# A change to a kernel

A Trainium2 kernel in Tile for eight cores. Each change is traced through the code before it is run; then its result is given, and at the end why.

## The inputs

From the reference program:

~~~python
kernel_name = 'mk_sandwich_d1_jaxref_r4_3aec03'
~~~

The reference program's inputs, by name, type and shape, before any split over the cores:

~~~text
L0_attn_x: bfloat16 [8, 512, 512]
L0_attn_W_DKV: bfloat16 [512, 128]
L0_attn_b_DKV: bfloat16 [128]
L0_attn_W_DQ: bfloat16 [512, 128]
L0_attn_b_DQ: bfloat16 [128]
L0_attn_W_UK: bfloat16 [128, 512]
L0_attn_b_UK: bfloat16 [512]
L0_attn_W_UV: bfloat16 [128, 512]
L0_attn_b_UV: bfloat16 [512]
L0_attn_W_UQ: bfloat16 [128, 512]
L0_attn_b_UQ: bfloat16 [512]
L0_attn_W_KR: bfloat16 [512, 32]
L0_attn_b_KR: bfloat16 [32]
L0_attn_W_QR: bfloat16 [512, 32]
L0_attn_b_QR: bfloat16 [32]
L0_attn_W_O: bfloat16 [512, 512]
L0_attn_b_O: bfloat16 [512]
L0_ffn_router_weight: bfloat16 [16, 512]
L0_ffn_e_bias: bfloat16 [16]
L0_ffn_w_up: bfloat16 [16, 512, 256]
L0_ffn_w_down: bfloat16 [16, 256, 512]
L0_ffn_shared_up: bfloat16 [512, 1024]
L0_ffn_shared_down: bfloat16 [1024, 512]
~~~

## The kernel

This version passes the check below.

~~~python
import math
import numpy as np
import concourse.bass as bass
from concourse import mybir
F32 = mybir.dt.float32
BF16 = mybir.dt.bfloat16
F16 = mybir.dt.float16
I32 = mybir.dt.int32
U32 = mybir.dt.uint32
ACT = mybir.ActivationFunctionType
ALU = mybir.AluOpType
AX = mybir.AxisListType
MESH = ("core_a", "core_b", "hbm")
def input_shard_spec():
    return {"L0_attn_x": (MESH, None, None)}
def _rope_table():
    pos = np.arange(512, dtype=np.float32)[:, None]
    div = np.exp(np.arange(0, 32, 2, dtype=np.float32) * np.float32(-math.log(10000.0) / 32))
    pe = np.zeros((512, 32), dtype=np.float32)
    pe[:, 0::2] = np.sin(pos * div)
    pe[:, 1::2] = np.cos(pos * div)
    return pe
def kernel(tc, ins, outs):
    nc = tc.nc
    out = outs[0]
    g = {k[3:]: v for k, v in ins.items()}
    x = g["attn_x"]
    import ml_dtypes
    ident_np = np.eye(128, dtype=np.float32)
    identf_d = nc.inline_tensor(ident_np, name="identf")
    identb_d = nc.inline_tensor(ident_np.astype(ml_dtypes.bfloat16), name="identb")
    pe_np = np.tile(_rope_table().T, (4, 1)).astype(np.float32)
    pe_np[32:96] = 0.0
    pe_d = nc.inline_tensor(pe_np, name="pet")
    i16 = np.arange(16, dtype=np.float32)
    consts = np.concatenate([i16[:4], i16, 32 * i16 + 1, 480 - 32 * i16, np.ones(16)])
    iot_d = nc.inline_tensor(np.tile(consts[None], (128, 1)).astype(np.float32), name="iotas")
    slot_d = nc.inline_tensor(np.tile(np.arange(1, 1025)[None], (128, 1)).astype(np.float16), name="slots")
    tri_d = nc.inline_tensor(np.triu(np.ones((128, 128)), 1).astype(ml_dtypes.bfloat16), name="tri")
    from contextlib import ExitStack
    es = ExitStack()
    with es:
        W = es.enter_context(tc.sbuf_pool(name="W", bufs=1))
        S = es.enter_context(tc.sbuf_pool(name="S", bufs=1))
        R = es.enter_context(tc.sbuf_pool(name="R", bufs=2))
        R1 = es.enter_context(tc.sbuf_pool(name="R1", bufs=1))
        PS = es.enter_context(tc.psum_pool(name="PS", bufs=2))
        PA = es.enter_context(tc.psum_pool(name="PA", bufs=4))
        xs = ExitStack()
        X = xs.enter_context(tc.sbuf_pool(name="X", bufs=1))
        ats = ExitStack()
        A = ats.enter_context(tc.sbuf_pool(name="A", bufs=1))
        Q = ats.enter_context(tc.sbuf_pool(name="Q", bufs=3))
        def big(dt=F32):
            return PS.tile([128, 1024], dt, name="big")
        def acc(dt=F32):
            return PA.tile([128, 512], dt, name="acc")
        nc.scalar.preload_act_table_set("natural_log_exp_and_others")
        xt = X.tile([128, 4, 512], BF16, name="xt")
        xv = x[:, :, :].rearrange("b (t p) d -> p (b t) d", p=128)
        identb = W.tile([128, 128], BF16, name="identb_s")
        nc.gpsimd.dma_start(out=identb[:], in_=identb_d[:, :])
        for t in range(4):
            (nc.sync, nc.scalar)[t % 2].dma_start(out=xt[:, t, :], in_=xv[:, t, :])
        def wload(name, kt, n, eng, pool=None):
            t = (pool or W).tile([128, kt, n], BF16, name="w_" + name)
            eng.dma_start(out=t[:], in_=g[name][:, :].rearrange("(k p) n -> p k n", p=128))
            return t
        wkr0 = wload("attn_W_KR", 4, 32, nc.sync, A)
        wqr0 = wload("attn_W_QR", 4, 32, nc.sync, A)
        wdkv = wload("attn_W_DKV", 4, 128, nc.scalar, A)
        wdq = wload("attn_W_DQ", 4, 128, nc.sync, A)
        NB = 24
        bias_rows = A.tile([NB, 128], BF16, name="bias_rows")
        nc.vector.memset(bias_rows[:], 0.0)
        for r0, nm in ((20, "attn_b_DKV"), (21, "attn_b_DQ")):
            nc.gpsimd.dma_start(out=bias_rows[r0:r0 + 1, :], in_=g[nm][:].unsqueeze(0))
        for r0, nm in ((22, "attn_b_KR"), (23, "attn_b_QR")):
            nc.gpsimd.dma_start(
                out=bias_rows[r0:r0 + 1, :].rearrange("o (j c) -> o j c", c=32),
                in_=g[nm][:].unsqueeze(0).unsqueeze(0).broadcast_to([1, 4, 32]),
            )
        for r0, nm in ((0, "attn_b_UK"), (8, "attn_b_UQ")):
            nc.gpsimd.dma_start(out=bias_rows[r0:r0 + 8, 32:96], in_=g[nm][:].rearrange("(r c) -> r c", c=64))
        nc.gpsimd.dma_start(out=bias_rows[16:20, :], in_=g["attn_b_UV"][:].rearrange("(r c) -> r c", c=128))
        wukp = A.tile([128, 8, 128], BF16, name="wukp")
        wuqp = A.tile([128, 8, 128], BF16, name="wuqp")
        for w_, nm in ((wukp, "attn_W_UK"), (wuqp, "attn_W_UQ")):
            nc.gpsimd.memset(w_[:], 0.0)
            w0 = wload(nm, 1, 512, nc.scalar, A)
            nc.gpsimd.tensor_copy(w_[:, :, 32:96], w0[:, 0, :].rearrange("p (i c) -> p i c", c=64))
        pet = A.tile([128, 512], F32, name="pet_s")
        nc.sync.dma_start(out=pet[:], in_=pe_d[:, :])
        wuv = wload("attn_W_UV", 1, 512, nc.sync, A)
        wo = wload("attn_W_O", 4, 512, nc.sync, X)
        bo = X.tile([1, 512], BF16, name="bo")
        nc.gpsimd.dma_start(out=bo[:], in_=g["attn_b_O"][:].unsqueeze(0))
        rw = A.tile([16, 512], BF16, name="rw")
        nc.gpsimd.dma_start(out=rw[:], in_=g["ffn_router_weight"][:, :])
        eb = W.tile([128, 16], BF16, name="eb")
        nc.gpsimd.dma_start(out=eb[:], in_=g["ffn_e_bias"][:].unsqueeze(0).broadcast_to([128, 16]))
        iot = W.tile([128, 68], F32, name="iot")
        nc.gpsimd.dma_start(out=iot[:], in_=iot_d[:, :])
        slots = W.tile([128, 1024], F16, name="slots")
        nc.gpsimd.dma_start(out=slots[:], in_=slot_d[:, :])
        tri = W.tile([128, 128], BF16, name="tri_s")
        nc.gpsimd.dma_start(out=tri[:], in_=tri_d[:, :])
        identf = W.tile([128, 128], F32, name="identf_s")
        nc.gpsimd.dma_start(out=identf[:], in_=identf_d[:, :])
        wsu = wload("ffn_shared_up", 4, 1024, nc.sync)
        wsd = wload("ffn_shared_down", 8, 512, nc.sync)
        wall = W.tile([128, 16, 2048], BF16, name="wall")
        for e in range(16):
            nc.sync.dma_start(out=wall[:, e, 0:1024].rearrange("p (k i) -> p k i", k=4), in_=g["ffn_w_up"][e, :, :].rearrange("(k p) i -> p k i", p=128))
            nc.sync.dma_start(out=wall[:, e, 1024:2048].rearrange("p (k h) -> p k h", k=2), in_=g["ffn_w_down"][e, :, :].rearrange("(k p) h -> p k h", p=128))
        ones_row = W.tile([1, 128], BF16, name="ones_row")
        nc.vector.memset(ones_row[:], 1.0)
        onesb = W.tile([128, 128], BF16, name="onesb")
        nc.vector.memset(onesb[:], 1.0)
        onesf = W.tile([128, 1], F32, name="onesf")
        nc.vector.memset(onesf[:], 1.0)
        epsT = W.tile([128, 1], F32, name="epsT")
        nc.vector.memset(epsT[:], 1e-5)
        wkr = A.tile([128, 4, 4, 32], BF16, name="wkr")
        wqr = A.tile([128, 4, 4, 32], BF16, name="wqr")
        nc.vector.tensor_copy(wkr[:], wkr0[:].unsqueeze(2).broadcast_to([128, 4, 4, 32]))
        nc.vector.tensor_copy(wqr[:], wqr0[:].unsqueeze(2).broadcast_to([128, 4, 4, 32]))
        def ln_coef(mv, n, tag):
            rs = R.tile([128, n], F32, name="rs" + tag)
            nc.scalar.activation(rs[:], mv[:, :, 1], ACT.Ln, bias=epsT[:], scale=1.0)
            nc.scalar.activation(rs[:], rs[:], ACT.Exp, scale=-0.5)
            nm = R.tile([128, n], F32, name="nm" + tag)
            nc.vector.scalar_tensor_tensor(nm[:], mv[:, :, 0], -1.0, rs[:], ALU.mult, ALU.mult)
            return rs, nm
        def stats(mv, i, src, tag):
            st = R.tile([128, 6], F32, name="st" + tag)
            nc.vector.bn_stats(st[:], src)
            nc.vector.bn_aggr(mv[:, i, :], st[:])
        xnT = A.tile([128, 4, 512], BF16, name="xnT")
        for t in range(4):
            mv = R.tile([128, 1, 2], F32, name="mva")
            stats(mv, 0, xt[:, t, :], "a")
            rs, nm = ln_coef(mv, 1, "a")
            xn = Q.tile([128, 512], BF16, name="xn")
            nc.vector.tensor_scalar(xn[:], xt[:, t, :], rs[:], nm[:], ALU.mult, ALU.add)
            pt = acc(BF16)
            for k in range(4):
                nc.tensor.transpose(pt[:, 128 * k:128 * k + 128], xn[:, 128 * k:128 * k + 128], identb[:])
            nc.scalar.copy(xnT[:, :, 128 * t:128 * t + 128], pt[:].rearrange("p (k c) -> p k c", k=4))
        pb = acc()
        nc.tensor.matmul(pb[:, 0:NB], lhsT=bias_rows[:], rhs=identb[0:NB, 0:NB], start=True, stop=True)
        bcol = W.tile([128, NB], F32, name="bcol")
        nc.vector.tensor_copy(bcol[:], pb[:, 0:NB])
        kr = A.tile([128, 512], BF16, name="kr")
        qr = A.tile([128, 512], BF16, name="qr")
        kS = A.tile([128, 8, 512], BF16, name="kS")
        qS = A.tile([128, 8, 512], BF16, name="qS")
        for w, dst, bi in ((wkr, kr, 22), (wqr, qr, 23)):
            p = acc()
            for k in range(4):
                nc.tensor.matmul(p[:], lhsT=w[:, k].rearrange("p j c -> p (j c)"), rhs=xnT[:, k, :], start=(k == 0), stop=(k == 3))
            nc.vector.scalar_tensor_tensor(dst[:], p[:], bcol[:, bi:bi + 1], pet[:], ALU.add, ALU.mult)
        ckv = A.tile([128, 512], BF16, name="ckv")
        cq = A.tile([128, 512], BF16, name="cq")
        for w, dst, bi in ((wdkv, ckv, 20), (wdq, cq, 21)):
            p = acc()
            for k in range(4):
                nc.tensor.matmul(p[:], lhsT=w[:, k, :], rhs=xnT[:, k, :], start=(k == 0), stop=(k == 3))
            nc.scalar.activation(dst[:], p[:], ACT.Identity, bias=bcol[:, bi:bi + 1])
        def kq(pi):
            for w, src, dst, b0, rp in ((wukp, ckv, kS, 0, kr), (wuqp, cq, qS, 8, qr)):
                p = acc()
                nc.tensor.matmul(p[:], lhsT=w[:, pi, :], rhs=src[:], start=True, stop=True)
                nc.vector.scalar_tensor_tensor(dst[:, pi, :], p[:], bcol[:, b0 + pi:b0 + pi + 1], rp[:], ALU.add, ALU.add)
        vA = [A.tile([128, 16, 33], BF16, name=f"v{i}") for i in range(4)]
        def vproj(kt):
            p = acc()
            nc.tensor.matmul(p[:], lhsT=ckv[:, 128 * kt:128 * kt + 128], rhs=wuv[:, 0, :], start=True, stop=True)
            nc.vector.tensor_copy(vA[kt][:, :, 0:32], p[:].rearrange("p (h c) -> p h c", c=32))
            nc.vector.memset(vA[kt][:, :, 32:33], 1.0)
        isq = 1.0 / math.sqrt(32.0)
        ctxT = [X.tile([128, 512], BF16, name=f"ctx{i}") for i in range(4)]
        rall = S.tile([128, 64], F32, name="rall")
        def finish_ctx(av, hg, half):
            a3 = av[:, 0:264].rearrange("p (q c) -> p q c", c=33)
            rc = rall[:, 32 * half + 8 * hg:32 * half + 8 * hg + 8]
            nc.vector.reciprocal(rc, a3[:, :, 32])
            cn = Q.tile([128, 2, 128], BF16, name="cn")
            nc.vector.tensor_tensor(
                cn[:].rearrange("p q (h c) -> p (q h) c", c=32), a3[:, :, 0:32],
                rc.unsqueeze(2).broadcast_to([128, 8, 32]), ALU.mult)
            yield
            pt = acc(BF16)
            for q in range(2):
                nc.tensor.transpose(pt[:, 128 * q:128 * q + 128], cn[:, q, :], identb[:])
            nc.vector.tensor_scalar(ctxT[hg][:, 256 * half:256 * half + 256], pt[:, 0:256], bcol[:, 16 + hg:17 + hg], None, ALU.add)
        def scores(i):
            half, pi, kp = i // 16, (i % 16) // 2, i % 2
            sc = big()
            for kk in range(2):
                kt = 2 * kp + kk
                for j in range(2):
                    nc.tensor.matmul(
                        sc[:, 512 * j + 256 * kk:512 * j + 256 * kk + 256],
                        lhsT=kS[64 * j:64 * j + 64, pi, 128 * kt:128 * kt + 128],
                        rhs=qS[64 * j:64 * j + 64, pi, 256 * half:256 * half + 256],
                        start=True, stop=True, tile_position=(64 * j, 0))
            P = Q.tile([128, 1024], BF16, name="P")
            nc.scalar.activation(P[:], sc[:], ACT.Exp, scale=isq)
            return P
        def values(i, P, av):
            pi, kp = (i % 16) // 2, i % 2
            hg, pr_ = pi // 2, pi % 2
            for kk in range(2):
                kt = 2 * kp + kk
                for j in range(2):
                    hl = 2 * pr_ + j
                    for q in range(2):
                        c0 = 33 * (4 * q + hl)
                        b0 = 512 * j + 256 * kk + 128 * q
                        nc.tensor.matmul(
                            av[:, c0:c0 + 33], lhsT=P[:, b0:b0 + 128], rhs=vA[kt][:, 4 * hg + hl, :],
                            start=(pr_ == 0 and kt == 0 and j == 0 and q == 0),
                            stop=(pr_ == 1 and kt == 3 and j == 1 and q == 1))
        def attn_max(hg, half):
            av = acc()
            for hl in range(4):
                pi, j = 2 * hg + hl // 2, hl % 2
                for q in range(2):
                    t = 2 * half + q
                    sc = acc()
                    nc.tensor.matmul(sc[:], lhsT=qS[64 * j:64 * j + 64, pi, 128 * t:128 * t + 128],
                                     rhs=kS[64 * j:64 * j + 64, pi, :], start=True, stop=True, tile_position=(64 * j, 0))
                    nb = Q.tile([128, 1], F32, name="nb")
                    nc.vector.tensor_reduce(nb[:], sc[:], AX.X, ALU.max)
                    nc.vector.tensor_scalar(nb[:], nb[:], -isq, None, ALU.mult)
                    P = Q.tile([128, 1024], BF16, name="P")
                    nc.scalar.activation(P[:, 0:512], sc[:], ACT.Exp, scale=isq, bias=nb[:])
                    pt = acc(BF16)
                    for kt in range(4):
                        nc.tensor.transpose(pt[:, 128 * kt:128 * kt + 128], P[:, 128 * kt:128 * kt + 128], identb[:])
                    PT = Q.tile([128, 512], BF16, name="xn")
                    nc.vector.tensor_copy(PT[:], pt[:])
                    c0 = 33 * (4 * q + hl)
                    for kt in range(4):
                        nc.tensor.matmul(av[:, c0:c0 + 33], lhsT=PT[:, 128 * kt:128 * kt + 128], rhs=vA[kt][:, 4 * hg + hl, :],
                                         start=(hl == 0 and q == 0 and kt == 0), stop=(hl == 3 and q == 1 and kt == 3))
            for _ in finish_ctx(av, hg, half):
                pass
        zr = S.tile([128, 4, 512], F32, name="zr")
        nmz = S.tile([128, 4], F32, name="nmz")
        xnTb = S.tile([128, 4, 512], BF16, name="xnTb")
        xn2b = S.tile([128, 4, 512], BF16, name="xn2b")
        D = [None, None]
        s8 = [S.tile([128, 2, 8], F32, name=f"s8{i}") for i in range(2)]
        w12 = [S.tile([128, 2, 2], F32, name=f"w12{i}") for i in range(2)]
        ems = [S.tile([128, 2, 16], F32, name=f"em{i}") for i in range(2)]
        ens = [S.tile([128, 2, 16], F32, name=f"en{i}") for i in range(2)]
        cwrs = [S.tile([128, 2, 16], F32, name=f"cwr{i}") for i in range(2)]
        ecs = [S.tile([1, 16], I32, name=f"ecs{i}") for i in range(2)]
        rwT = W.tile([128, 4, 16], BF16, name="rwT")
        def router_weights():
            pr = acc()
            for k in range(4):
                nc.tensor.matmul(pr[:, 16 * k:16 * k + 16], lhsT=rw[:, 128 * k:128 * k + 128], rhs=identb[0:16, 0:16], start=True, stop=True)
            nc.vector.tensor_copy(rwT[:].rearrange("p k e -> p (k e)"), pr[:, 0:64])
        los_of = {}
        def post_attn(half):
            t0 = 2 * half
            late = half == 1
            mv = R.tile([128, 2, 2], F32, name="mvb")
            ps = []
            for i in range(2):
                t = t0 + i
                p = acc()
                for k in range(4):
                    nc.tensor.matmul(p[:], lhsT=ctxT[k][:, 128 * t:128 * t + 128], rhs=wo[:, k, :], start=(k == 0), stop=False)
                    if k == 1 and not late:
                        yield
                nc.tensor.matmul(p[:], lhsT=ones_row[:], rhs=bo[:], start=False, stop=True)
                if not late:
                    stats(mv, i, p[:], "b")
                ps.append(p)
                yield
            if late:
                for i in range(2):
                    stats(mv, i, ps[i][:], "b")
            rs, nm = ln_coef(mv, 2, "b")
            nc.vector.tensor_copy(nmz[:, t0:t0 + 2], nm[:])
            yield
            if not late:
                yield
            mv = R.tile([128, 2, 2], F32, name="mvc")
            for i in range(2):
                t = t0 + i
                nc.vector.scalar_tensor_tensor(zr[:, t, :], ps[i][:], rs[:, i:i + 1], xt[:, t, :], ALU.mult, ALU.add)
                if i == 0 and not late:
                    yield
            for i in range(2):
                stats(mv, i, zr[:, t0 + i, :], "c")
            yield
            rs, nm = ln_coef(mv, 2, "c")
            yield
            if not late:
                yield
            los = []
            xns = []
            for i in range(2):
                t = t0 + i
                if late:
                    nc.scalar.activation(xn2b[:, t, :], zr[:, t, :], ACT.Identity, scale=rs[:, i:i + 1], bias=nm[:, i:i + 1])
                xn2 = R.tile([128, 512], F32, name="xn2")
                nc.vector.tensor_scalar(xn2[:], zr[:, t, :], rs[:, i:i + 1], nm[:, i:i + 1], ALU.mult, ALU.add)
                xns.append(xn2)
                if not late:
                    nc.gpsimd.tensor_copy(xn2b[:, t, :], xn2[:])
            if not late:
                yield
            for i in range(2):
                t = t0 + i
                xn2 = xns[i]
                lo = R.tile([128, 512], BF16, name="lo")
                nc.vector.tensor_tensor(lo[:], xn2[:], xn2b[:, t, :], ALU.subtract)
                los.append(lo)
            los_of[half] = los
        def logits(half):
            t0 = 2 * half
            late = half == 1
            los = los_of[half]
            xloT = R1.tile([128, 4, 256], BF16, name="xloT")
            for part in range(2):
                pts = []
                for i in range(2):
                    t = t0 + i
                    src = los[i][:] if part else xn2b[:, t, :]
                    pt = acc(BF16)
                    pts.append(pt)
                    for k in range(4):
                        nc.tensor.transpose(pt[:, 128 * k:128 * k + 128], src[:, 128 * k:128 * k + 128], identb[:])
                for i, pt in enumerate(pts):
                    t = t0 + i
                    dst = xloT[:, :, 128 * i:128 * i + 128] if part else xnTb[:, :, 128 * t:128 * t + 128]
                    pv = pt[:].rearrange("p (k c) -> p k c", k=4)
                    nc.scalar.copy(dst, pv)
                yield
            pl = acc()
            for i in range(2):
                for part in range(2):
                    for k in range(4):
                        src = xloT[:, k, 128 * i:128 * i + 128] if part else xnTb[:, k, 128 * (t0 + i):128 * (t0 + i) + 128]
                        nc.tensor.matmul(pl[:, 16 * i:16 * i + 16], lhsT=src, rhs=rwT[:, k, :],
                                         start=(i == 0 and part == 0 and k == 0), stop=(i == 1 and part == 1 and k == 3))
            yield
            en = ens[half]
            nc.scalar.activation(en[:].rearrange("p i e -> p (i e)"), pl[:, 0:32], ACT.Exp, scale=-1.0)
        def route(half):
            en = ens[half]
            sg = R.tile([128, 2, 16], F32, name="sg")
            nc.vector.tensor_scalar(en[:], en[:], 1.0, None, ALU.add)
            nc.vector.reciprocal(sg[:], en[:])
            sb = R.tile([128, 8, 4], F32, name="sb")
            nc.vector.tensor_tensor(sb[:].rearrange("p (i g) e -> p i (g e)", i=2), sg[:], eb[:].unsqueeze(1).broadcast_to([128, 2, 16]), ALU.add)
            yield
            s6 = R.tile([128, 8, 6], F32, name="s6")
            nc.vector.tensor_tensor(s6[:, :, 0:3], sb[:, :, 0:3], sb[:, :, 1:4], ALU.add)
            nc.vector.tensor_tensor(s6[:, :, 3:5], sb[:, :, 0:2], sb[:, :, 2:4], ALU.add)
            nc.vector.tensor_tensor(s6[:, :, 5:6], sb[:, :, 0:1], sb[:, :, 3:4], ALU.add)
            gs = R.tile([128, 2, 8], F32, name="gs")
            nc.vector.memset(gs[:, :, 4:8], -1e30)
            nc.vector.tensor_reduce(gs[:, :, 0:4], s6[:].rearrange("p (i g) c -> p i g c", i=2), AX.X, ALU.max)
            gi = R.tile([128, 2, 8], U32, name="gi")
            ei = R.tile([128, 2, 8], U32, name="ei")
            gx = R.tile([128, 2, 8], F32, name="gx")
            gm = R.tile([128, 2, 4], F32, name="gm")
            g2 = R.tile([128, 2, 4], F32, name="g2")
            ms = R.tile([128, 2, 16], F32, name="ms")
            em = ems[half]
            e2 = R.tile([128, 2, 16], F32, name="e2")
            def top2(vals, idx, io, n, hot, hot2):
                for i in range(2):
                    nc.vector.max(gx[:, i, :], vals[:, i, :])
                    nc.vector.max_index(idx[:, i, :], gx[:, i, :], vals[:, i, :])
                idf = R.tile([128, 2, 2], F32, name="idf")
                nc.vector.tensor_copy(idf[:], idx[:, :, 0:2])
                iob = io.unsqueeze(1).broadcast_to([128, 2, n])
                nc.vector.tensor_tensor(hot[:], iob, idf[:, :, 0:1].broadcast_to([128, 2, n]), ALU.is_equal)
                nc.vector.tensor_tensor(hot2[:], iob, idf[:, :, 1:2].broadcast_to([128, 2, n]), ALU.is_equal)
                nc.vector.tensor_tensor(hot[:], hot[:], hot2[:], ALU.add)
            yield
            top2(gs, gi, iot[:, 0:4], 4, gm, g2)
            nc.vector.tensor_tensor(ms[:].rearrange("p i (g e) -> p (i g) e", e=4), sb[:],
                                    gm[:].rearrange("p i g -> p (i g)").unsqueeze(2).broadcast_to([128, 8, 4]), ALU.mult)
            top2(ms, ei, iot[:, 4:20], 16, em, e2)
            yield
            wg = R.tile([128, 2, 16], F32, name="wg")
            nc.vector.tensor_tensor(wg[:], em[:], sg[:], ALU.mult)
            ws = R.tile([128, 2], F32, name="ws")
            nc.vector.tensor_reduce(ws[:], wg[:], AX.X, ALU.add)
            nc.vector.tensor_scalar(ws[:], ws[:], 1e-20, None, ALU.add)
            nc.vector.reciprocal(ws[:], ws[:])
            cwr = cwrs[half]
            nc.vector.tensor_tensor(cwr[:], wg[:], ws[:].unsqueeze(2).broadcast_to([128, 2, 16]), ALU.mult)
            nc.vector.tensor_scalar(cwr[:], cwr[:], 1e-18, None, ALU.max)
            nc.scalar.activation(cwr[:], cwr[:], ACT.Ln)
            nc.scalar.activation(cwr[:], cwr[:], ACT.Exp, scale=0.5)
            yield
            emb = R.tile([128, 2, 16], BF16, name="emb")
            nc.vector.tensor_copy(emb[:], em[:])
            pd = acc()
            nc.tensor.matmul(pd[:, 32:48], lhsT=onesb[:], rhs=emb[:, 0, :], start=True, stop=False)
            nc.tensor.matmul(pd[:, 32:48], lhsT=onesb[:], rhs=emb[:, 1, :], start=False, stop=False)
            nc.tensor.matmul(pd[:, 0:16], lhsT=tri[:], rhs=emb[:, 0, :], start=False, stop=False)
            nc.tensor.matmul(pd[:, 16:32], lhsT=tri[:], rhs=emb[:, 1, :], start=False, stop=False)
            nc.tensor.matmul(pd[:, 16:32], lhsT=onesb[:], rhs=emb[:, 0, :], start=False, stop=True)
            pos = R.tile([128, 2, 16], F32, name="pos")
            nc.vector.tensor_copy(pos[:].rearrange("p i e -> p (i e)"), pd[:, 0:32])
            nn = R.tile([128, 16], F32, name="nn")
            nc.vector.tensor_scalar(nn[:], pd[:, 32:48], 1.0 / 32, -0.515625, ALU.mult, ALU.add)
            nc.vector.tensor_scalar(nn[:], nn[:], 12582912.0, None, ALU.add)
            nc.vector.tensor_scalar(nn[:], nn[:], 12582912.0, 0.0, ALU.subtract, ALU.max)
            oc = R.tile([128, 16], F32, name="oc")
            nc.vector.tensor_tensor_scan(oc[:], iot[:, 52:68], nn[:], 0.0, ALU.mult, ALU.add)
            yield
            dl = R.tile([128, 16], F32, name="dl")
            nc.vector.tensor_tensor(dl[:], oc[:], nn[:], ALU.subtract)
            nc.vector.scalar_tensor_tensor(dl[:], dl[:], 32.0, iot[:, 36:52], ALU.mult, ALU.add)
            gp = R.tile([128, 2, 16], F32, name="gp")
            nc.vector.scalar_tensor_tensor(gp[:], pos[:], 31.5, dl[:].unsqueeze(1).broadcast_to([128, 2, 16]), ALU.is_ge, ALU.mult)
            sm = R.tile([128, 2, 16], F32, name="sm")
            nc.vector.tensor_tensor(sm[:], pos[:], iot[:, 20:36].unsqueeze(1).broadcast_to([128, 2, 16]), ALU.add)
            nc.vector.tensor_tensor(sm[:], sm[:], gp[:], ALU.add)
            nc.vector.tensor_tensor(sm[:], sm[:], em[:], ALU.mult)
            s8h, w12h = s8[half], w12[half]
            for i in range(2):
                nc.vector.max(s8h[:, i, :], sm[:, i, :])
            le = R1.tile([1, 16, 16], F32, name="le")
            nc.vector.tensor_tensor(le[:], oc[0:1, :].unsqueeze(1).broadcast_to([1, 16, 16]),
                                    iot[0:1, 4:20].unsqueeze(2).broadcast_to([1, 16, 16]), ALU.is_le)
            ef = R.tile([1, 16], F32, name="ef")
            nc.vector.tensor_reduce(ef[:], le[:], AX.X, ALU.add)
            nc.vector.tensor_scalar(ecs[half][:], ef[:], 15.0, None, ALU.min)
            yield
            yield
            wq = R.tile([128, 16], F32, name="wq")
            for i in range(2):
                for j in range(2):
                    nc.vector.scalar_tensor_tensor(wq[:], sm[:, i, :], s8h[:, i, j:j + 1], cwr[:, i, :], ALU.is_equal, ALU.mult, accum_out=w12h[:, i, j:j + 1])
            D[half] = R1.tile([128, 2, 1024], BF16, name="D")
            for i in range(2):
                D2 = R1.tile([128, 1024], BF16, name="D2")
                nc.vector.tensor_scalar(D[half][:, i, :], slots[:], s8h[:, i, 0:1], w12h[:, i, 0:1], ALU.is_equal, ALU.mult)
                nc.vector.tensor_scalar(D2[:], slots[:], s8h[:, i, 1:2], w12h[:, i, 1:2], ALU.is_equal, ALU.mult)
                nc.vector.tensor_tensor(D[half][:, i, :], D[half][:, i, :], D2[:], ALU.add)
        def loop():
            kq(0)
            kq(1)
            vproj(0)
            fillers = []
            Ps = {0: scores(0), 1: scores(1)}
            for i in range(32):
                half, pi, kp = i // 16, (i % 16) // 2, i % 2
                if pi % 2 == 0 and kp == 0:
                    av = acc()
                if i == 0:
                    for kt in range(1, 4):
                        vproj(kt)
                    router_weights()
                values(i, Ps.pop(i), av)
                if i + 2 < 32:
                    Ps[i + 2] = scores(i + 2)
                if half == 0 and kp == 0 and pi + 2 < 8:
                    kq(pi + 2)
                for f in list(fillers):
                    if next(f, 0) is not None and f in fillers:
                        fillers.remove(f)
                if pi % 2 == 1 and kp == 1:
                    f = finish_ctx(av, pi // 2, half)
                    next(f)
                    fillers.insert(0, f)
                    if pi == 7 and half == 0:
                        in_range(0)
                        fillers.append(post_attn(0))
                yield
            for f in fillers:
                for _ in f:
                    pass
        def in_range(half):
            okr = R.tile([128, 32], F32, name="okr")
            rh = rall[:, 32 * half:32 * half + 32]
            nc.vector.tensor_scalar(okr[:], rh, 1e-30, None, ALU.is_ge)
            nc.vector.scalar_tensor_tensor(okr[:], rh, 1e20, okr[:], ALU.is_le, ALU.mult, accum_out=okc[:, half:half + 1])
        okc = S.tile([128, 2], F32, name="okc")
        for f in loop():
            pass
        in_range(1)
        pf = acc()
        nc.tensor.matmul(pf[0:1, 0:1], lhsT=okc[:, 0:1], rhs=onesf[:, 0:1], start=True, stop=False)
        nc.tensor.matmul(pf[0:1, 0:1], lhsT=okc[:, 1:2], rhs=onesf[:, 0:1], start=False, stop=True)
        flag = S.tile([1, 1], I32, name="flag")
        nc.vector.tensor_scalar(flag[:], pf[0:1, 0:1], 8191.5, None, ALU.is_lt)
        rv = nc.values_load(flag[:], min_val=0, max_val=1)
        with tc.If(rv != 0, preferred_fallthrough_block=False):
            for half in range(2):
                for hg in range(4):
                    attn_max(hg, half)
            for _ in post_attn(0):
                pass
        ats.close()
        def drain(*gens):
            gens = list(gens)
            while gens:
                for f in list(gens):
                    if next(f, 0) is not None:
                        gens.remove(f)
        gB = post_attn(1)
        next(gB)
        next(gB)
        lg = logits(0)
        drain(lg)
        with tc.high_priority():
            drain(route(0))
        drain(gB)
        xs.close()
        M = es.enter_context(tc.sbuf_pool(name="M", bufs=1))
        M2 = es.enter_context(tc.sbuf_pool(name="M2", bufs=2))
        NR = 15
        RG = es.enter_context(tc.sbuf_pool(name="RG", bufs=NR))
        ring = {}
        queue = []
        def pump(limit):
            while queue and len(ring) < limit:
                half, c = queue.pop(0)
                ev = nc.sync.value_load(ecs[half][0:1, c:c + 1], min_val=0, max_val=15)
                r = RG.tile([128, 2048], BF16, name="ring")
                nc.sync.dma_start(out=r[:], in_=wall[:, bass.ds(ev, 1), :].rearrange("p o f -> p (o f)"))
                ring[half, c] = r
        def wchunk(half, ch):
            return wall[:, ch, :] if ch < 16 else ring[half, ch - 16][:]
        def shared_up(half, ash):
            for m in range(4):
                p = acc()
                for mm in range(2):
                    for k in range(4):
                        c0 = 128 * (2 * m + mm)
                        nc.tensor.matmul(p[:, 256 * mm:256 * mm + 256], lhsT=wsu[:, k, c0:c0 + 128],
                                         rhs=xnTb[:, k, 256 * half:256 * half + 256], start=(k == 0), stop=(k == 3))
                r = M2.tile([128, 512], BF16, name="r")
                nc.scalar.activation(r[:], p[:], ACT.Relu)
                nc.scalar.activation(ash[:, 2 * m:2 * m + 2, :].rearrange("p m n -> p (m n)"), r[:], ACT.Square)
                yield
        def shared_down(ash, accum):
            for i in range(2):
                for m in range(8):
                    nc.tensor.matmul(accum[:, 512 * i:512 * i + 512], lhsT=ash[:, m, 128 * i:128 * i + 128], rhs=wsd[:, m, :], start=(m == 0), stop=False)
                yield
        def moe(half, accum):
            DwT = M.tile([128, 8, 256], BF16, name="DwT")
            xgs = {}
            def dispatch(sh):
                xg = xgs[sh] = M2.tile([128, 4, 512], BF16, name="xg")
                for k in range(4):
                    p = acc()
                    for i in range(2):
                        nc.tensor.matmul(p[:], lhsT=xn2b[:, 2 * half + i, 128 * k:128 * k + 128], rhs=D[half][:, i, 512 * sh:512 * sh + 512], start=(i == 0), stop=(i == 1))
                    if k < 3:
                        nc.scalar.copy(xg[:, k, :], p[:])
                    else:
                        nc.vector.tensor_copy(xg[:, k, :], p[:])
            dispatch(0)
            yield
            dispatch(1)
            yield
            for sp in range(4):
                pt = acc(BF16)
                for st in range(2):
                    for i in range(2):
                        s0 = 256 * sp + 128 * st
                        nc.tensor.transpose(pt[:, 256 * st + 128 * i:256 * st + 128 * i + 128], D[half][:, i, s0:s0 + 128], identb[:])
                nc.vector.tensor_scalar(DwT[:, 2 * sp:2 * sp + 2, :].rearrange("p s n -> p (s n)"), pt[:], 0.0, None, ALU.is_gt)
                if sp % 2:
                    yield
            for sp in (0, 1, 2, 3):
                    sh, s2 = sp // 2, sp % 2
                    xg = xgs[sh]
                    ncol = 8 if sp < 3 else 7
                    pu = acc()
                    for cc in range(ncol):
                        w = wchunk(half, 8 * sp + cc)
                        for m in range(2):
                            for k in range(4):
                                nc.tensor.matmul(pu[:, 256 * m + 32 * cc:256 * m + 32 * cc + 32],
                                                 lhsT=w[:, 256 * k + 128 * m:256 * k + 128 * m + 128],
                                                 rhs=xg[:, k, 256 * s2 + 32 * cc:256 * s2 + 32 * cc + 32],
                                                 start=(k == 0), stop=(k == 3))
                    r = M2.tile([128, 2, 256], BF16, name="r2")
                    a = M2.tile([128, 2, 256], BF16, name="r2a")
                    nw = 32 * ncol
                    nc.scalar.activation(r[:, :, 0:nw], pu[:].rearrange("p (m n) -> p m n", m=2)[:, :, 0:nw], ACT.Relu)
                    nc.vector.tensor_tensor(a[:, :, 0:nw], r[:, :, 0:nw], r[:, :, 0:nw], ALU.mult)
                    yield
                    for st in range(2):
                        n4 = min(4, ncol - 4 * st)
                        py = acc()
                        for kk in range(2):
                            for c4 in range(n4):
                                w = wchunk(half, 8 * sp + 4 * st + c4)
                                nc.tensor.matmul(py[32 * c4:32 * c4 + 32, :], lhsT=a[:, kk, 128 * st + 32 * c4:128 * st + 32 * c4 + 32],
                                                 rhs=w[:, 1024 + 512 * kk:1536 + 512 * kk], start=(kk == 0), stop=(kk == 1), tile_position=(0, 32 * c4))
                        for c4 in range(n4):
                            ring.pop((half, 8 * sp + 4 * st + c4 - 16), None)
                        pump(NR - 4)
                        y = M2.tile([128, 512], BF16, name="y")
                        if st:
                            nc.scalar.copy(y[0:32 * n4, :], py[0:32 * n4, :])
                        else:
                            nc.vector.tensor_copy(y[0:32 * n4, :], py[0:32 * n4, :])
                        yield
                        last = sp == 3 and st == 1
                        for i in range(2):
                            nc.tensor.matmul(accum[:, 512 * i:512 * i + 512], lhsT=DwT[0:32 * n4, 2 * sp + st, 128 * i:128 * i + 128], rhs=y[0:32 * n4, :], start=False, stop=last)
        ov = out[:, :, :].rearrange("r (t p) d -> t p r d", p=128)
        def final(half, accum):
            t0 = 2 * half
            for i in range(2):
                t = t0 + i
                mv = R.tile([128, 1, 2], F32, name="mvd")
                p = accum[:, 512 * i:512 * i + 512]
                stats(mv, 0, p, "d")
                rs, nm = ln_coef(mv, 1, "d")
                nc.vector.tensor_tensor(nm[:], nm[:], nmz[:, t:t + 1], ALU.add)
                tmp = R.tile([128, 512], F32, name="xn2")
                nc.scalar.activation(tmp[:], p, ACT.Identity, bias=nm[:], scale=rs[:])
                yo = M2.tile([128, 512], BF16, name="yo")
                nc.vector.tensor_tensor(yo[:], tmp[:], zr[:, t, :], ALU.add)
                for c in range(2):
                    every = RG.tile([128, 2048], BF16, name="ring")
                    ev = every[:].rearrange("p (r f) -> p r f", r=8)
                    with tc.collective(replica_groups=[list(range(8))], shared_outs=[ev], sems=1) as cc:
                        (recv,) = cc.sems
                        inc = cc.remote_dma_broadcast_einops(ev, yo[:, 256 * c:256 * c + 256], remote_sem=recv, repeat="R p f -> S p R f")
                        cc.wait_inc(recv, inc, acquire=[ev])
                    nc.sync.dma_start(out=ov[t][:, :, 256 * c:256 * c + 256], in_=ev)
        def chain(*gens):
            for f in gens:
                yield from f
        queue += [(0, c) for c in range(15)]
        pump(NR)
        ash = M.tile([128, 8, 256], BF16, name="ash")
        accA = big()
        drain(shared_up(0, ash))
        drain(shared_down(ash, accA))
        def second():
            yield from logits(1)
            r1 = route(1)
            while True:
                with tc.high_priority():
                    if next(r1, 0) is not None:
                        return
                yield
        drain(second(), moe(0, accA))
        queue += [(1, c) for c in range(15)]
        pump(NR - 4)
        ash = M.tile([128, 8, 256], BF16, name="ash")
        accB = big()
        drain(shared_up(1, ash))
        drain(shared_down(ash, accB))
        final(0, accA)
        drain(moe(1, accB))
        final(1, accB)
~~~

## The check

Each version is built for the chip and then run in the instruction-level simulator with its race detector on. The run must end, and the outputs must be finite and agree with the reference within bounds. A version can fail by a data race, a semaphore race, a deadlock, NaN or inf, wrong values, a read of memory that it has not written, or a refusal by the build. The simulator fills memory that was never written with NaN and refuses most reads of bytes that still belong to an earlier tile. Tile gives a tile its slot at its first write; tiles of one tag take their slots in the order in which the code first writes them, while other ready work may be reordered; a deadlock over slots is found when the kernel is built.

## Change 1, to the kernel above

~~~diff
--- before.py
+++ after.py
@@ -46,6 +46,14 @@
         R1 = es.enter_context(tc.sbuf_pool(name="R1", bufs=1))
         PS = es.enter_context(tc.psum_pool(name="PS", bufs=2))
         PA = es.enter_context(tc.psum_pool(name="PA", bufs=4))
+        E1 = es.enter_context(tc.sbuf_pool(name="E1", bufs=1))
+        E2 = es.enter_context(tc.sbuf_pool(name="E2", bufs=2))
+        def drain(*gens):
+            gens = list(gens)
+            while gens:
+                for f in list(gens):
+                    if next(f, 0) is not None:
+                        gens.remove(f)
         xs = ExitStack()
         X = xs.enter_context(tc.sbuf_pool(name="X", bufs=1))
         ats = ExitStack()
@@ -498,28 +506,41 @@
         nc.tensor.matmul(pf[0:1, 0:1], lhsT=okc[:, 1:2], rhs=onesf[:, 0:1], start=False, stop=True)
         flag = S.tile([1, 1], I32, name="flag")
         nc.vector.tensor_scalar(flag[:], pf[0:1, 0:1], 8191.5, None, ALU.is_lt)
+        drain(logits(0))
+        drain(route(0))
         rv = nc.values_load(flag[:], min_val=0, max_val=1)
         with tc.If(rv != 0, preferred_fallthrough_block=False):
             for half in range(2):
                 for hg in range(4):
                     attn_max(hg, half)
-            for _ in post_attn(0):
-                pass
+            drain(post_attn(0))
+            drain(logits(0))
+            drain(route(0))
         ats.close()
-        def drain(*gens):
-            gens = list(gens)
-            while gens:
-                for f in list(gens):
-                    if next(f, 0) is not None:
-                        gens.remove(f)
+        def shared_up(half, ash):
+            for m in range(4):
+                p = acc()
+                for mm in range(2):
+                    for k in range(4):
+                        c0 = 128 * (2 * m + mm)
+                        nc.tensor.matmul(p[:, 256 * mm:256 * mm + 256], lhsT=wsu[:, k, c0:c0 + 128],
+                                         rhs=xnTb[:, k, 256 * half:256 * half + 256], start=(k == 0), stop=(k == 3))
+                r = E2.tile([128, 512], BF16, name="r")
+                nc.scalar.activation(r[:], p[:], ACT.Relu)
+                nc.scalar.activation(ash[:, 2 * m:2 * m + 2, :].rearrange("p m n -> p (m n)"), r[:], ACT.Square)
+                yield
+        def shared_down(ash, accum):
+            for i in range(2):
+                for m in range(8):
+                    nc.tensor.matmul(accum[:, 512 * i:512 * i + 512], lhsT=ash[:, m, 128 * i:128 * i + 128], rhs=wsd[:, m, :], start=(m == 0), stop=False)
+                yield
         gB = post_attn(1)
         next(gB)
         next(gB)
-        lg = logits(0)
-        drain(lg)
-        with tc.high_priority():
-            drain(route(0))
-        drain(gB)
+        ash = E1.tile([128, 8, 256], BF16, name="ash")
+        accA = big()
+        drain(gB, shared_up(0, ash))
+        drain(shared_down(ash, accA))
         xs.close()
         M = es.enter_context(tc.sbuf_pool(name="M", bufs=1))
         M2 = es.enter_context(tc.sbuf_pool(name="M2", bufs=2))
@@ -536,23 +557,6 @@
                 ring[half, c] = r
         def wchunk(half, ch):
             return wall[:, ch, :] if ch < 16 else ring[half, ch - 16][:]
-        def shared_up(half, ash):
-            for m in range(4):
-                p = acc()
-                for mm in range(2):
-                    for k in range(4):
-                        c0 = 128 * (2 * m + mm)
-                        nc.tensor.matmul(p[:, 256 * mm:256 * mm + 256], lhsT=wsu[:, k, c0:c0 + 128],
-                                         rhs=xnTb[:, k, 256 * half:256 * half + 256], start=(k == 0), stop=(k == 3))
-                r = M2.tile([128, 512], BF16, name="r")
-                nc.scalar.activation(r[:], p[:], ACT.Relu)
-                nc.scalar.activation(ash[:, 2 * m:2 * m + 2, :].rearrange("p m n -> p (m n)"), r[:], ACT.Square)
-                yield
-        def shared_down(ash, accum):
-            for i in range(2):
-                for m in range(8):
-                    nc.tensor.matmul(accum[:, 512 * i:512 * i + 512], lhsT=ash[:, m, 128 * i:128 * i + 128], rhs=wsd[:, m, :], start=(m == 0), stop=False)
-                yield
         def moe(half, accum):
             DwT = M.tile([128, 8, 256], BF16, name="DwT")
             xgs = {}
@@ -621,6 +625,7 @@
         ov = out[:, :, :].rearrange("r (t p) d -> t p r d", p=128)
         def final(half, accum):
             t0 = 2 * half
+            evs = [RG.tile([128, 2048], BF16, name="ring") for _ in range(4)]
             for i in range(2):
                 t = t0 + i
                 mv = R.tile([128, 1, 2], F32, name="mvd")
@@ -633,8 +638,7 @@
                 yo = M2.tile([128, 512], BF16, name="yo")
                 nc.vector.tensor_tensor(yo[:], tmp[:], zr[:, t, :], ALU.add)
                 for c in range(2):
-                    every = RG.tile([128, 2048], BF16, name="ring")
-                    ev = every[:].rearrange("p (r f) -> p r f", r=8)
+                    ev = evs[2 * i + c][:].rearrange("p (r f) -> p r f", r=8)
                     with tc.collective(replica_groups=[list(range(8))], shared_outs=[ev], sems=1) as cc:
                         (recv,) = cc.sems
                         inc = cc.remote_dma_broadcast_einops(ev, yo[:, 256 * c:256 * c + 256], remote_sem=recv, repeat="R p f -> S p R f")
@@ -645,10 +649,6 @@
                 yield from f
         queue += [(0, c) for c in range(15)]
         pump(NR)
-        ash = M.tile([128, 8, 256], BF16, name="ash")
-        accA = big()
-        drain(shared_up(0, ash))
-        drain(shared_down(ash, accA))
         def second():
             yield from logits(1)
             r1 = route(1)
@@ -660,10 +660,11 @@
         drain(second(), moe(0, accA))
         queue += [(1, c) for c in range(15)]
         pump(NR - 4)
-        ash = M.tile([128, 8, 256], BF16, name="ash")
+        ash = E1.tile([128, 8, 256], BF16, name="ash")
         accB = big()
         drain(shared_up(1, ash))
         drain(shared_down(ash, accB))
         final(0, accA)
+        pump(NR)
         drain(moe(1, accB))
         final(1, accB)
~~~

### Trace

1. The hunks in order.
- Pools `E1` (bufs=1) and `E2` (bufs=2) are opened below `X` and `A`; `drain` moves up.
- `logits(0)` and `route(0)` are traced before `values_load(flag)`, and again inside the `If` after `post_attn(0)`. They touch, among others, `xnTb`, `ens`, `ems`, `cwrs`, `s8`, `w12`, `ecs`, the `R` and `R1` tags, and `D[0]`.
- `shared_up` and `shared_down` move up; `r` goes from `M2` to `E2`, and `ash` from `M` to `E1`.
- `accA = big()` and `shared_up(0)` run beside `gB`, before `xs.close()`. The `high_priority` around `route(0)` goes.
- `final` creates four `ring` tiles first, and `pump(NR)` follows `final(0)`.

2. Names and order. `drain` is defined before its first call. `logits(0)` takes `los_of[0]` at its start. `post_attn(0)` sets that in its last statement, and `loop()` ends with `for f in fillers: for _ in f: pass`, so it is set. `rwT` is written at i == 0; `eb`, `tri`, `iot` and `slots` are loaded earlier in `W`. `xn2b` and `lo` for t = 0, 1 come from `post_attn(0)`. Every early read has a writer.

3. Space, attention phase, in bytes per partition with 32-byte rounding.
- `W`: `wall` 65536, `wsu` and `wsd` 16384, the rest 4192: 86112.
- `S`: `zr` 8192, `xnTb` and `xn2b` 8192, the rest 1440: 17824.
- `R`: 5696 × 2 = 11392. `R1`: 2048 + 1024 + 4096 + 2048 = 9216.
- `E1` 4096 and `E2` 2 × 1024: 6144.
- `X`: 4096 + 4096 + 1024 + 4096 = 13312. `A`: 43904. `Q`: 3616 × 3 = 10848.
The total is 198752, against about 208 KiB, which the Trainium skill gives as usable after the DMA scratch.

4. Space, expert phase. The base through `E2` is 86112 + 17824 + 11392 + 9216 + 6144 = 130688. `M` holds `DwT`, 4096. `M2` holds `xg` 4096, `r2`, `r2a`, `y` and `yo` 1024 each: 8192 × 2 = 16384. `RG` is 15 × 4096 = 61440. The sum is 212608, about 200 bytes below the usable space of about 212,800. The old version had 6144 more in `M` and `M2` and none in `E1` and `E2`, so the same sum. Pools still close last-in first-out: `ats`, then `xs`, then `M` opens.

5. Is the branch taken? `okc` sums 128 × 32 ones per half, so two good halves give 8192. The flag is 8192 < 8191.5, thus 0, and the body is skipped for ordinary denominators. State crossing the `If` must therefore be right on the skipped path.

6. Most crossing state is single `S` tiles: `xnTb`, `xn2b`, `zr`, `nmz`, `s8`, `w12`, `cwrs`, `ecs`. On the skipped path they keep the first computation; on the taken path the same tiles are rewritten inside the `If`. Both are consistent.

7. `D[0]` is different. `D[half] = R1.tile([128, 2, 1024], BF16, name="D")` runs twice while tracing. The second call lies inside the `If`, so `moe(0)` later names the inner tile, whose writes are skipped. Does that read find foreign or unwritten bytes? The tag has bufs=1, so both tiles occupy the only `D` slot, with the same shape and dtype, and the bytes are the outer `D` values that the skipped path needs. Values are right.

8. Could the ownership check still refuse it? The printed kernel holds a comparable case with a known result. Its `post_attn(0)` in the `If` assigns `los_of[0] = los`, two `R` tiles of tag `lo` written only inside the body; `logits(0)` after it then reads `los[i][:]`. On the skipped path those bytes too were written through the outer `lo` tiles, and that version passes with a flag of 0. The check therefore admits a read through a tile written in a skipped body whose slot holds the outer tile's data. The `D` case has one slot rather than two, so it has less freedom to land elsewhere. Some residual doubt stays, since the internals of the check are not printed.

9. Is the outer `D` write ordered with PE's read in `dispatch(0)` when the body is skipped? The writes are VectorE instructions before the `If`, which is scheduled as a unit. After it, VectorE runs `stats` and `zr` in `gB`, reading `ps[0]` and `ps[1]`. Those release `acc` slots that PE needs again: `shared_up(0)` takes four more `acc` tiles and `dispatch(0)` another four, with 4 slots. PE so waits on VectorE work later than `D`; the Trainium skill calls the VectorE queue strict FIFO, but that is issue order and alone is not completion. Each held VectorE consumer of PSUM comes after `D`, and a wait on it covers the earlier VectorE writes. The semaphore handling of the skipped branch is Tile's, as for `lo`. No unordered pair is visible.

10. PSUM slots around `gB`. `next(gB)` twice makes `ps[0]`, `ps[1]`: two of four `acc` slots. `shared_up(0)` uses p0 and p1; p2 waits for the Relu of p0, which depends only on `wsu` and `xnTb`. `gB` asks for no further `acc`. No cycle. `accA` takes one `big` slot after the last `sc`; `accB` takes the other, and `accA` ends in `final(0)`.
In `shared_up`, `start=(k == 0)` opens the second 256 columns after the first group is complete, so clearing the bank's bits loses no sum.

11. The `If` body's slots. `attn_max` holds `av` and needs `sc` and `pt`: three of four. The outer `pd`, `pl` and `pf` have their last readers before the block. Inside, the `R1` tiles `xloT`, `le`, `D`, `D2` wait on outer tiles with no later readers. No deadlock.

12. `ash` in `E1`: the second tile is first written in `shared_up(1)`, after the last `shared_down(0)` read has been traced, in a single slot. `r` has two slots and each is read by the next Square. Both close. Moving `shared_down` before `xs.close()` reads only `ash` and `wsd`.

13. Ring slots. `pump(NR)` loads (0,0)–(0,14): 15. In `moe(0)` the pops free all of them. Then `pump(NR - 4)` loads (1,0)–(1,10): 11. `final(0)` first-writes four tiles, 15 in all. The hoisted `tile()` calls take no slot; first writes run `evs[0]`, `[1]`, `[2]`, `[3]`, matching `2 * i + c`. The new `pump(NR)` then loads (1,11)–(1,14), each waiting for an `evs` store to finish. Those stores precede on the sync queue and wait only for the collective. No circle forms.

14. In `moe(1)`, `queue` is empty, so the inner `pump` does nothing, and `wchunk(1, 16..30)` finds all 15. `final(1)` needs four slots after the pops at sp = 2 and 3, none of which depends on `final(1)`. The peers run the same order, so the broadcast addresses agree.

15. `route(1)` writes `D[1]` into the one slot after `moe(0)` has traced its last `D[0]` read: `dispatch` and the transposes finish by about moe step 4, while `D[1]` comes after three yields of `logits(1)` and seven of `route(1)`. It closes.

16. Weighing. Space, slots, names and ring order all close. The riskiest new access is the post-`If` read of `D[0]`, named to a tile written only in the skipped body. It is closed by bufs=1 of `R1` and by the `lo` reads that already work this way. The forecast is a pass, with the remaining risk a refusal of that read.

Verdict before the run: it passes the check (chance of passing: 80 in 100).

### Result

The version read memory that it had not written, or went out of bounds.

~~~text
concourse.bass_interp.WorkerFailure: Worker process crashed during simulation: 1 (exit code 1), 2 (exit code 1), 3 (exit code 1), 4 (exit code 1), 5 (exit code 1), 6 (exit code 1), 7 (exit code 1), 8 (exit code 1)
Worker 1 raised RuntimeError: Attempt to read data for sbuf tensor D_2580 (id: 417) accessed memory that's potentially conflicting with
- D_1163 (line 456, id: 174)
(The other workers' errors are in this exception's `raised`, and on stderr.)
~~~

## Why change 1 failed

Another version passed the same check. Against the failing version:

~~~diff
--- before.py
+++ after.py
@@ -453,7 +453,8 @@
             for i in range(2):
                 for j in range(2):
                     nc.vector.scalar_tensor_tensor(wq[:], sm[:, i, :], s8h[:, i, j:j + 1], cwr[:, i, :], ALU.is_equal, ALU.mult, accum_out=w12h[:, i, j:j + 1])
-            D[half] = R1.tile([128, 2, 1024], BF16, name="D")
+            if half == 1:
+                D[1] = R1.tile([128, 2, 1024], BF16, name="D")
             for i in range(2):
                 D2 = R1.tile([128, 1024], BF16, name="D2")
                 nc.vector.tensor_scalar(D[half][:, i, :], slots[:], s8h[:, i, 0:1], w12h[:, i, 0:1], ALU.is_equal, ALU.mult)
@@ -506,6 +507,7 @@
         nc.tensor.matmul(pf[0:1, 0:1], lhsT=okc[:, 1:2], rhs=onesf[:, 0:1], start=False, stop=True)
         flag = S.tile([1, 1], I32, name="flag")
         nc.vector.tensor_scalar(flag[:], pf[0:1, 0:1], 8191.5, None, ALU.is_lt)
+        D[0] = R1.tile([128, 2, 1024], BF16, name="D")
         drain(logits(0))
         drain(route(0))
         rv = nc.values_load(flag[:], min_val=0, max_val=1)
~~~

`D[half] = R1.tile([128, 2, 1024], BF16, name="D")` now runs twice for half 0: in `drain(route(0))` before the `If`, and again inside it. Python runs the body while building, so `D[0]` ends as the inner tile. The flag is 1 only if the count falls below 8191.5. With all 8192 denominators in range the device skips the body, so only the outer tile is written. `moe(0, accA)` then reads `D[half]` under the inner name. The message fits: `D_2580` (id 417), the inner tile, is read while its bytes belong to `D_1163` (id 174), the outer one. The difference of 243 ids equals the count of SBUF tiles that the code creates after the outer `D`, up to and including the inner one. The deciding rule is the checker's: most reads, this matmul's among them, must go through the tile that owns the bytes.

`D[0] = R1.tile(...)` before both calls, with allocation in `route` left under `if half == 1:`, gives both computations and the later reads one tile. That cures the ownership fault on either path. In the original kernel `route(0)` ran once, after the `If`, so its tile was the one read.

On a chip likely only the checker objects: `R1` has bufs=1, so both tiles use the same `D` slot and the wanted bytes lie there. This was not run.

The trace in hindsight. Step 7 found the exact place and stopped at "Values are right", which answers a question about bytes, not about ownership. Step 8 is a false step: "The check therefore admits a read through a tile written in a skipped body whose slot holds the outer tile's data." It drew a general rule from `los_of[0]` in the passing kernel without knowing why that read is accepted. The message refutes the rule for `D`. The check's stated text, which "refuses most reads of bytes that still belong to an earlier tile", together with step 5's skipped branch and step 7's two tiles, already pointed to the failure. One slot guarantees that the bytes belong to the outer tile; step 8 counted it as a comfort. Step 16 repeated the error. Step 9's order argument rests on likely slot reuse and proves less than it says. The `R` sum of 5696 and the seven yields of `route` recount correctly.

To carry over. When a computation is repeated inside a runtime `If`, check that any pool tile read after the join is created once before the branch and written through that same tile on both paths. A shared slot holding the right bytes does not meet the checker's ownership rule.
